# A change to a kernel

A Trainium2 kernel in Tile for eight cores. Each change is traced through the code before it is run; then its result is given, and at the end why.

## The inputs

From the reference program:

~~~python
kernel_name = 'mk_xattn_ffn_d1_seqx_r8_5b2e82'
~~~

The reference program's inputs, by name, type and shape, before any split over the cores:

~~~text
x: bfloat16 [16, 128, 128]
ctx_1024: bfloat16 [16, 128, 128]
L0_xattn_Wq: bfloat16 [128, 128]
L0_xattn_bq: bfloat16 [128]
L0_xattn_Wk: bfloat16 [128, 128]
L0_xattn_bk: bfloat16 [128]
L0_xattn_Wv: bfloat16 [128, 128]
L0_xattn_bv: bfloat16 [128]
L0_xattn_Wo: bfloat16 [128, 128]
L0_xattn_bo: bfloat16 [128]
L0_ffn_w1: bfloat16 [4, 128, 512]
L0_ffn_b1: bfloat16 [4, 512]
L0_ffn_w2: bfloat16 [4, 512, 128]
L0_ffn_b2: bfloat16 [4, 128]
L0_ffn_wr: bfloat16 [128, 4]
L0_ffn_br: bfloat16 [4]
~~~

## The kernel

This version passes the check below.

~~~python
import numpy as np
import concourse.bass as bass
import concourse.tile as tile
from concourse import mybir
from concourse.libnrt import PhysicalAddress, get_dma_mask_from_physical, logical_to_physical_core_id
BF = mybir.dt.bfloat16
F32 = mybir.dt.float32
ALU = mybir.AluOpType
ACT = mybir.ActivationFunctionType
AX = mybir.AxisListType
ET = mybir.EngineType
R8 = float(1.0 / np.sqrt(8.0))
EPS = 1e-5
def _bf16_terms(x, n):
    r = []
    for _ in range(n):
        b = np.float32(np.sqrt(max(x, 0.0)))
        b = (b.view(np.uint32) & np.uint32(0xFFFF0000)).view(np.float32)
        r.append(float(b))
        x -= float(b) ** 2
    return r
EPS3 = _bf16_terms(128 * EPS, 3)
def input_shard_spec():
    sh = (("core_a", "core_b", "hbm"), None, None)
    return {"x": sh, "ctx_1024": sh}
def _bc(ap, axis, n):
    a = ap.unsqueeze(axis)
    shape = list(a.shape)
    shape[axis] = n
    return a.broadcast_to(shape)
def kernel(tc, ins, outs):
    nc = tc.nc
    out = outs[0]
    g = lambda n: ins[n]
    with (
        tc.sbuf_pool(name="sb", bufs=1) as sb,
        tc.psum_pool(name="ps", bufs=2) as ps,
    ):
        with tc.manual_schedule(engines={ET.Activation, ET.DVE, ET.PE, ET.SP, ET.Pool}):
            o_sb = body(tc, nc, g, sb, ps)
        got = nc.dram_tensor("gathered", [8, 2, 128, 128], BF, kind="Internal")
        mark = nc.dram_tensor("mark", [1, 1], BF, kind="Internal")
        halves = [got[:, b, :, :] for b in range(2)]
        res = out[:, :, :].rearrange("(r b) s d -> b r s d", b=2)
        with tc.collective(replica_groups=[list(range(8))], shared_outs=halves, sems=2) as cc:
            for arm in tc.SwitchCoreId([ET.Pool, ET.SP]):
                rank = arm.logical % 8
                root = [logical_to_physical_core_id(arm.logical - rank + r, arm.node_id_4, trn_type="TRN2") for r in range(8)]
                to = PhysicalAddress.from_phys(root[0], node_id=arm.node_id_4)
                mask = get_dma_mask_from_physical(int(arm) % 128, root[0])
                for b in range(2):
                    cc.remote_dma(got[rank, b, :, :], o_sb[b][:], remote_sem=cc.sems[b], pid=to.pnc, routing_id=to.rid, dma_engine_mask=mask)
                if rank == 0:
                    nc.sync.dma_start(out=mark[:, :], in_=o_sb[1][0:1, 0:1])
                    for b in range(2):
                        total = sum(get_dma_mask_from_physical(p, root[0]).bit_count() for p in root)
                        cc.wait_inc(cc.sems[b], total, acquire=[halves[b]])
                        nc.sync.dma_start(out=res[b], in_=halves[b])
def body(tc, nc, g, sb, ps):
    V, S, PE, GP = nc.vector, nc.scalar, nc.tensor, nc.gpsimd
    def T(shape, name, dt=BF):
        return sb.tile(shape, dt, name=name)
    def P(tag, name, dt=F32):
        return ps.tile([128, 512 if dt == F32 else 1024], dt, name=name, tag=tag)
    def mm(o, l, r, start=False, stop=True):
        PE.matmul(o, l, r, start=start, stop=stop, skip_group_check=True)
    x_sb, c_sb = T([128, 2, 128], "x_sb"), T([128, 2, 128], "c_sb")
    wq, wk, wv, wo = (T([128, 128], n) for n in ("wq", "wk", "wv", "wo"))
    w1, w2 = T([128, 4, 512], "w1"), T([128, 4, 4, 128], "w2")
    w1r, w1c = T([128, 4, 512], "w1r"), T([128, 4, 512], "w1c")
    wr, wrr, wrd = T([128, 4], "wr"), T([128, 4], "wrr"), T([128, 4], "wrd", F32)
    wrh, wrl = T([128, 4], "wrh"), T([128, 4], "wrl")
    bqk = T([128, 2], "bqk")
    bor, xb = T([128, 128], "bor"), T([128, 2, 128], "xb", F32)
    epr = T([128, 4], "epr")
    b1T = T([128, 4, 4], "b1T")
    b2p, bvp = T([128, 128], "b2p"), T([128, 128], "bvp")
    D = nc.sync.dma_start
    D(out=wq[:], in_=g("L0_xattn_Wq")[:, :])
    S.dma_start(out=c_sb[:], in_=g("ctx_1024")[:, :, :].rearrange("b s d -> s b d"))
    D(out=x_sb[:], in_=g("x")[:, :, :].rearrange("b s d -> s b d"))
    S.dma_start(out=wk[:], in_=g("L0_xattn_Wk")[:, :])
    D(out=bqk[:, 1:2], in_=g("L0_xattn_bk")[:].unsqueeze(1))
    D(out=bqk[:, 0:1], in_=g("L0_xattn_bq")[:].unsqueeze(1))
    S.preload_act_table_set("natural_log_exp_and_others")
    sh = T([128, 160], "sh")
    ident = sh[:, 15:143]
    blk = T([128, 16], "blk")
    msk = T([128, 16, 32], "msk")
    kte, kto = T([128, 2, 144], "kte"), T([128, 2, 144], "kto")
    row0p = T([128, 144], "row0p")
    row0 = row0p[:, 15:143]
    cTp = T([128, 2, 144], "cTp")
    cT = cTp[:, :, 15:143]
    gb, gbp = T([128, 4, 4], "gb"), T([128, 16, 4], "gbp")
    nmk = T([128, 4, 4, 4], "nmk")
    one, cen = T([128, 4], "one"), T([128, 128], "cen")
    lg = T([128, 2, 8], "lg", F32)
    mhalf, eps, ve = T([128, 1], "mhalf", F32), T([128, 1], "eps", F32), T([128, 2], "ve", F32)
    zz = T([128, 128], "zz")
    xT2 = T([128, 2, 128], "xT2")
    V.memset(zz[:], 0.0)
    V.memset(sh[:], 0.0)
    V.memset(blk[:], 1.0)
    V.memset(msk[:], 0.0)
    V.memset(eps[:], EPS)
    V.memset(kte[:], 0.0)
    V.memset(kto[:], 0.0)
    V.memset(bvp[:], 0.0)
    V.memset(row0p[:], 0.0)
    V.memset(row0p[0:1, 15:143], 1.0)
    V.memset(cTp[:], 0.0)
    V.memset(xT2[:], 1.0)
    GP.affine_select(out=sh[:], in_=sh[:], pattern=[[-1, 160]], compare_op=ALU.not_equal, fill=1.0, base=15, channel_multiplier=1)
    GP.affine_select(out=blk[:], in_=blk[:], pattern=[[-8, 16]], compare_op=ALU.is_ge, fill=0.0, base=0, channel_multiplier=1)
    GP.affine_select(out=blk[:], in_=blk[:], pattern=[[8, 16]], compare_op=ALU.is_ge, fill=0.0, base=7, channel_multiplier=-1)
    GP.affine_select(out=msk[:], in_=msk[:], pattern=[[-1, 16], [0, 32]], compare_op=ALU.is_ge, fill=-1.0e30, base=0, channel_multiplier=1)
    GP.memset(one[:], 1.0)
    GP.memset(nmk[:], 1.0)
    GP.affine_select(out=nmk[:], in_=nmk[:], pattern=[[1, 4], [0, 4], [-1, 4]], compare_op=ALU.not_equal, fill=0.0, base=0, channel_multiplier=0)
    GP.tensor_scalar(out=cen[:], in0=ident, scalar1=-1.0 / 128, scalar2=None, op0=ALU.add)
    blkq = T([128, 16], "blkq")
    GP.tensor_scalar(out=blkq[:], in0=blk[:], scalar1=bqk[:, 0:1], scalar2=R8, op0=ALU.mult, op1=ALU.mult)
    GP.memset(mhalf[:], -0.5)
    GP.memset(wrl[:], 0.0)
    GP.memset(lg[:], -1.0e30)
    GP.memset(b2p[:], 0.0)
    GP.memset(epr[:], 0.0)
    for i, e in enumerate(EPS3):
        GP.memset(epr[0:1, i:i + 1], e)
    D(out=wv[:], in_=g("L0_xattn_Wv")[:, :])
    D(out=bvp[0:1, :], in_=g("L0_xattn_bv")[:].unsqueeze(0))
    w1d = g("L0_ffn_w1")[:, :, :].rearrange("e d h -> d e h")
    w1rd = g("L0_ffn_w1")[:, 127, :].unsqueeze(0).broadcast_to([128, 4, 512])
    D(out=wo[:], in_=g("L0_xattn_Wo")[:, :])
    D(out=bor[:], in_=g("L0_xattn_bo")[:].unsqueeze(0).broadcast_to([128, 128]))
    D(out=w1[:, 0:2, :], in_=w1d[:, 0:2, :])
    D(out=w1r[:, 0:2, :], in_=w1rd[:, 0:2, :])
    D(out=w1[:, 2:4, :], in_=w1d[:, 2:4, :])
    D(out=w1r[:, 2:4, :], in_=w1rd[:, 2:4, :])
    with nc.allow_non_contiguous_dma("2048 biases"):
        D(out=b1T[:], in_=g("L0_ffn_b1")[:, :].rearrange("e (p j) -> p e j", j=4))
    D(out=w1c[127:128, :, :], in_=g("L0_ffn_b1")[:, :].unsqueeze(0))
    D(out=w2[:], in_=g("L0_ffn_w2")[:, :, :].rearrange("e (h j) d -> h e j d", j=4))
    D(out=wr[:], in_=g("L0_ffn_wr")[:, :])
    D(out=wrr[:], in_=g("L0_ffn_wr")[127, :].unsqueeze(0).broadcast_to([128, 4]))
    D(out=wrh[127:128, :], in_=g("L0_ffn_br")[:].unsqueeze(0))
    D(out=b2p[0:4, :], in_=g("L0_ffn_b2")[:, :])
    ws = T([128, 1], "ws", F32)
    wqc = T([128, 128], "wqc")
    V.tensor_reduce(out=ws[:], in_=wq[:], axis=AX.X, op=ALU.add)
    V.scalar_tensor_tensor(out=wqc[:], in0=ws[:].broadcast_to([128, 128]), scalar=-1.0 / 128, in1=wq[:], op0=ALU.mult, op1=ALU.add)
    xT = T([128, 2, 128], "xT")
    wkT, wvT, wqT = (T([128, 128], n) for n in ("wkT", "wvT", "wqT"))
    woTb = T([128, 257], "woTb")
    woT = woTb[:, 0:256].rearrange("p (c d) -> p c d", c=2)
    boc = woTb[:, 256:257]
    st1 = T([128, 2, 6], "st1", F32)
    mv1 = T([128, 2, 2], "mv1", F32)
    ln1 = T([128, 2], "ln1", F32)
    std1, rst1 = T([128, 2], "std1", F32), T([128, 2], "rst1", F32)
    dmy = P("o", "dmy")
    def warm(n, t):
        for _ in range(n):
            mm(t[:, 384:512], zz[:], zz[:], start=True)
    warm(23, dmy)
    cT_p = P("tr", "cT_p", BF)
    for b in range(2):
        PE.transpose(cT_p[:, b * 128:(b + 1) * 128], c_sb[:, b, :], ident)
    V.tensor_copy(cT, cT_p[:, 0:256].rearrange("p (b s) -> p b s", b=2))
    wq_p = P("tr", "wq_p", BF)
    PE.transpose(wq_p[:, 0:128], wqc[:], ident)
    S.copy(wqT[:], wq_p[:, 0:128])
    xT_p = P("o", "xT_p", BF)
    for b in range(2):
        PE.transpose(xT_p[:, b * 128:(b + 1) * 128], x_sb[:, b, :], ident)
    V.tensor_copy(xT[:].rearrange("p b s -> p (b s)"), xT_p[:, 0:256])
    wk_p = P("o", "wk_p", BF)
    PE.transpose(wk_p[:, 0:128], wk[:], ident)
    S.copy(wkT[:], wk_p[:, 0:128])
    for b in range(2):
        V.bn_stats(out=st1[:, b, :], in_=x_sb[:, b, :])
    q_p, k_p = [P("s", "q_p0"), P("s", "q_p1")], [P("h", "k_p0e"), P("h", "k_p0o"), P("o", "k_p1")]
    qT = T([128, 2, 128], "qT")
    warm(3, q_p[0])
    mm(q_p[0][:, 0:128], wqT[:], xT[:, 0, :], start=True)
    for i in range(2):
        mm(k_p[i][:, 0:128], wkT[:], cTp[:, 0, 15:143], start=True)
    mm(k_p[2][:, 0:128], wkT[:], cTp[:, 1, 15:143], start=True)
    mm(q_p[1][:, 0:128], wqT[:], xT[:, 1, :], start=True)
    V.tensor_scalar(out=kte[:, 0, 15:143], in0=k_p[0][:, 0:128], scalar1=bqk[:, 1:2], scalar2=None, op0=ALU.add)
    for b in range(2):
        V.bn_aggr(out=mv1[:, b, :], in_=st1[:, b, :])
    S.mul(qT[:, 0, :], q_p[0][:, 0:128], R8)
    S.activation(kte[:, 1, 15:143], k_p[2][:, 0:128], ACT.Identity, bias=bqk[:, 1:2])
    S.activation(kto[:, 0, 14:142], k_p[1][:, 0:128], ACT.Identity, bias=bqk[:, 1:2])
    pr = [T([128, 16, 128], f"pr{b}") for b in range(2)]
    sc = [None, None]
    def qk_mul(b, r, u0, n, eng=V):
        base = (kte, kto)[r][:, b, 2 * u0:2 * u0 + 128]
        src = bass.AP(tensor=base.tensor, offset=base.offset, ap=[base.ap[0], [2, n], [1, 128]])
        o = pr[b][:].rearrange("p (u r) s -> p r u s", r=2)[:, r, u0:u0 + n, :]
        eng.tensor_tensor(out=o, in0=_bc(qT[:, b, :], 1, n), in1=src, op=ALU.mult)
    def qk_mm(b, r, u0, n):
        if sc[b] is None:
            sc[b] = P("s", f"sc{b}")
        for u in range(u0, u0 + n):
            w = 2 * u + r
            mm(sc[b][:, w * 16:w * 16 + 16], pr[b][:, w, :], blk[:], start=(w == 0), stop=False)
    dg = T([128, 2, 128], "dg")
    kb = T([128, 32], "kb")
    kbw = T([128, 2, 256], "kbw")
    v = T([128, 2, 128], "v")
    cbo = T([128, 1], "cbo", F32)
    def w1_sub(eng, e, lo=0, hi=512):
        eng.tensor_tensor(out=w1c[0:127, e, lo:hi], in0=w1[0:127, e, lo:hi], in1=w1r[0:127, e, lo:hi], op=ALU.subtract)
    def wr_sub():
        GP.tensor_tensor(out=wrd[0:127, :], in0=wr[0:127, :], in1=wrr[0:127, :], op=ALU.subtract)
        GP.tensor_copy(wrh[0:127, :], wrd[0:127, :])
        GP.tensor_tensor(out=wrl[0:127, :], in0=wrd[0:127, :], in1=wrh[0:127, :], op=ALU.subtract)
    qk_mul(0, 0, 0, 8)
    qk_mul(0, 1, 0, 4)
    kb_p = P("tr", "kb_p")
    kbw_p = P("o", "kbw_p")
    def kbw_ev(b):
        S.copy(kbw[:, b, :].rearrange("p (w h) -> p w h", h=16), kbw_p[:].rearrange("p (w b h) -> p b w h", b=2, h=16)[:, b])
    vs = [T([128, 4, 128], f"vs{b}") for b in range(2)]
    vs_p = [None, None]
    bv_dh = bvp[:].rearrange("o (h d) -> o d h", d=8)
    def vs_bias(b, tag, w0, w1_):
        if vs_p[b] is None:
            vs_p[b] = P(tag, f"vs_p{b}")
        for w in range(w0, w1_):
            mm(vs_p[b][:, w * 128:(w + 1) * 128], row0p[:, w:w + 128], bv_dh, start=(w == 0), stop=False)
    def vs_mm(b):
        for w in range(4):
            mm(vs_p[b][:, w * 128:(w + 1) * 128], cTp[:, b, w:w + 128], wvT[:])
    def vs_ev(b):
        S.copy(vs[b][:].rearrange("p w c -> p (w c)"), vs_p[b][:])
    def fill(n, t):
        for _ in range(n):
            mm(t[:, 384:512], zz[:], zz[:])
    mm(kbw_p[:], ident, msk[:].rearrange("p w c -> p (w c)"), start=True, stop=False)
    mm(kb_p[:, 0:16], kte[:, 0, 15:143], blkq[:], start=True, stop=False)
    mm(kb_p[:, 16:32], kte[:, 1, 15:143], blkq[:])
    S.activation(ln1[:], mv1[:, :, 1], ACT.Ln, bias=eps[:])
    S.copy(kb[:], kb_p[:, 0:32])
    S.activation(std1[:], ln1[:], ACT.Exp, scale=0.5)
    wv_p = P("h", "wv_p", BF)
    PE.transpose(wv_p[:, 0:128], wv[:], ident)
    for w in range(16):
        mm(kbw_p[:, w * 32:(w + 1) * 32], sh[:, w:w + 128], kb[:], stop=(w == 15))
    S.mul(qT[:, 1, :], q_p[1][:, 0:128], R8)
    S.activation(kto[:, 1, 14:142], k_p[2][:, 0:128], ACT.Identity, bias=bqk[:, 1:2])
    V.tensor_scalar(out=dg[:, 0, :], in0=ident, scalar1=std1[:, 0:1], scalar2=None, op0=ALU.mult)
    qk_mul(0, 1, 4, 4)
    S.copy(wvT[:].rearrange("p (d h) -> p h d", d=8), wv_p[:, 0:128].rearrange("p (h d) -> p h d", d=8))
    wop = T([128, 128], "wop")
    GP.tensor_copy(wop[:].rearrange("o (d h) -> o d h", d=8), wo[:].rearrange("o (h d) -> o d h", d=8))
    GP.tensor_tensor(out=xb[:], in0=x_sb[:], in1=_bc(bor[:], 1, 2), op=ALU.add)
    qk_mul(1, 1, 4, 4, GP)
    w1_sub(GP, 0)
    kbw_ev(0)
    qk_mul(1, 0, 0, 8)
    qk_mm(0, 0, 0, 8)
    S.activation(rst1[:], ln1[:], ACT.Exp, scale=-0.5)
    qk_mm(0, 1, 0, 4)
    qk_mm(0, 1, 4, 4)
    mm(sc[0][:, 0:256], dg[:, 0, :], kbw[:, 0, :], stop=False)
    wo_p = P("o", "wo_p")
    mm(wo_p[:, 0:128], wop[:], ident, start=True)
    mm(wo_p[:, 128:256], wop[:], cen[:])
    mm(wo_p[:, 256:257], bor[:], ident[:, 0:1])
    vs_bias(0, "h", 0, 1)
    kbw_ev(1)
    S.copy(woTb[:], wo_p[:, 0:257])
    vs_bias(0, "h", 1, 4)
    vs_mm(0)
    qk_mm(1, 0, 0, 8)
    nm = T([128, 2, 16], "nm")
    a = [T([128, 16, 16], f"a{b}") for b in range(2)]
    ash = [T([128, 16, 16], f"ash{b}") for b in range(2)]
    def maxes(b):
        V.tensor_reduce(out=nm[:, b, :], in_=sc[b][:, 0:256].rearrange("p (w h) -> p h w", w=16), axis=AX.X, op=ALU.max, negate=True)
        mm(sc[b][:, 0:256], ident, _bc(nm[:, b, :], 1, 16))
        S.activation(a[b][:].rearrange("p w h -> p (w h)"), sc[b][:, 0:256], ACT.Exp, scale=rst1[:, b:b + 1])
    def shifts(b, w0, n):
        ap_ = P("tr", f"ash_p{b}{w0}")
        for k in range(n):
            w = w0 + k
            mm(ap_[:, k * 16:k * 16 + 16], sh[:, 30 - w:158 - w], a[b][:, w, :], start=(k == 0), stop=(k == n - 1))
        S.copy(ash[b][:, w0:w0 + n, :].rearrange("p w h -> p (w h)"), ap_[:, 0:n * 16])
    sm_p = [None]
    def sums(b):
        if sm_p[0] is None:
            sm_p[0] = P("h", "sm_p")
        for w in range(16):
            mm(sm_p[0][:, b * 16:(b + 1) * 16], ident, a[b][:, w, :], start=(w == 0), stop=(w == 15))
    maxes(0)
    pv = [T([128, 16, 128], f"pv{b}") for b in range(2)]
    o_p = [None, None]
    def av(b, w0, n):
        V.tensor_tensor(
            out=pv[b][:, w0:w0 + n, :].rearrange("p w (d h) -> p w d h", h=16),
            in0=_bc(v[:, b, :].rearrange("p (d h) -> p d h", h=16), 1, n) if w0 else vs[b][:, 0:n, :].rearrange("p w (d h) -> p w d h", h=16),
            in1=_bc((ash if w0 else a)[b][:, w0:w0 + n, :], 2, 8), op=ALU.mult)
    def av_mm(b, w0, n):
        if o_p[b] is None:
            o_p[b] = P("o", f"o_p{b}")
        for w in range(w0, w0 + n):
            mm(o_p[b][:, 0:128], pv[b][:, w, :], sh[:, w:w + 128] if w0 else ident, start=(w == 0), stop=(w == 15))
    v_p = P("o", "v_p")
    for b in range(2):
        mm(v_p[:, b * 128:(b + 1) * 128], row0, bv_dh, start=(b == 0), stop=False)
    for b in range(2):
        mm(v_p[:, b * 128:(b + 1) * 128], cTp[:, b, 15:143], wvT[:])
    mm(v_p[:, 256:257], cen[:], boc)
    vs_ev(0)
    qk_mul(1, 1, 0, 4)
    V.tensor_scalar(out=dg[:, 1, :], in0=ident, scalar1=std1[:, 1:2], scalar2=None, op0=ALU.mult)
    V.tensor_copy(v[:].rearrange("p b c -> p (b c)"), v_p[:, 0:256])
    qk_mm(1, 1, 0, 8)
    mm(sc[1][:, 0:256], dg[:, 1, :], kbw[:, 1, :], stop=False)
    w1_sub(GP, 1)
    vs_bias(1, "h", 0, 4)
    shifts(0, 4, 4)
    shifts(0, 8, 8)
    S.copy(cbo[:], v_p[:, 256:257])
    maxes(1)
    av(0, 0, 4)
    vs_mm(1)
    sums(0)
    av_mm(0, 0, 4)
    sm, rc = T([128, 2, 16], "sm", F32), T([128, 2, 128], "rc")
    rT = T([128, 2, 128], "rT", F32)
    oT = T([128, 2, 128], "oT")
    x2_p, x2T_p = [None, None], [None, None]
    sq, rst2 = T([128, 131], "sq"), T([128, 2], "rst2")
    x2, x2T = T([128, 2, 128], "x2", F32), T([128, 2, 128], "x2T", F32)
    def ln_act(b):
        S.activation(sm[:, b, :], sm_p[0][:, b * 16:(b + 1) * 16], ACT.Ln)
    def recip_act(b):
        S.activation(rc[:, b, :].rearrange("p (d h) -> p d h", h=16), _bc(sm[:, b, :], 1, 8), ACT.Exp, scale=-1.0)
    s_gp = [None, None]
    def sums_gp(b):
        src, n = a[b], 8
        while n:
            d = T([128, n, 16], f"sum{b}{n}", F32)
            GP.tensor_tensor(out=d[:], in0=src[:, 0:n, :], in1=src[:, n:2 * n, :], op=ALU.add)
            src, n = d, n // 2
        s_gp[b] = src
    def recip(b):
        V.reciprocal(sm[:, b, :], s_gp[b][:, 0, :])
    def rc_bc(b):
        GP.tensor_copy(rc[:, b, :].rearrange("p (d h) -> p d h", h=16), _bc(sm[:, b, :], 1, 8))
    def r_tr(b, ev):
        t = P("tr", f"rT_p{b}")
        mm(t[:, 0:128], rc[:, b, :], ident, start=True)
        ev(rT[:, b, :], t[:, 0:128])
    def norm(b):
        V.tensor_tensor(out=oT[:, b, :], in0=o_p[b][:, 0:128], in1=rT[:, b, :], op=ALU.mult)
    def x2c_seed(b):
        t = x2_p[b] = P("s", f"x2_p{b}")
        mm(t[:, 0:128], xT[:, b, :], cen[:], start=True, stop=False)
        mm(t[:, 0:128], boc.broadcast_to([128, 128]), cen[:], stop=False)
        mm(t[:, 128:131], row0, epr[:, 0:3], stop=False)
    def x2T_seed(b):
        t = x2T_p[b] = P("tr", f"x2T_p{b}")
        mm(t[:, 0:128], cen[:], xT[:, b, :], start=True, stop=False)
    def x2c_mm(b):
        mm(x2_p[b][:, 0:128], oT[:, b, :], woT[:, 1, :])
        mm(x2T_p[b][:, 0:128], woT[:, 1, :], oT[:, b, :])
    def ln2_stats(b):
        S.activation(sq[:], x2_p[b][:, 0:131], ACT.Square, scale=float(1.0 / np.sqrt(128.0)), accum_out=ve[:, b:b + 1])
        GP.tensor_tensor(out=rst2[:, b:b + 1], in0=ve[:, b:b + 1], in1=mhalf[:], op=ALU.pow)
    def x2T_ev(b):
        if b == 0:
            S.activation(x2T[:, b, :], x2T_p[b][:, 0:128], ACT.Identity, bias=cbo[:])
        else:
            V.tensor_scalar(out=x2T[:, b, :], in0=x2T_p[b][:, 0:128], scalar1=cbo[:], scalar2=None, op0=ALU.add)
    rb_p = [None, None]
    def x2_mm(b, tag):
        t = rb_p[b] = P(tag, f"rb_p{b}")
        mm(t[:, 128:256], oT[:, b, :], woT[:, 0, :], start=True, stop=False)
    def ln2_norm(b):
        mm(rb_p[b][:, 0:128], rst2[:, b:b + 1].broadcast_to([128, 128]), ident, stop=False)
        V.tensor_tensor(out=xT2[0:127, b, :], in0=rb_p[b][0:127, 0:128], in1=x2T[0:127, b, :], op=ALU.mult)
    def x2_add(b):
        V.tensor_tensor(out=x2[:, b, :], in0=rb_p[b][:, 128:256], in1=xb[:, b, :], op=ALU.add)
    RT = T([128, 4], "RT")
    top, hs = T([128, 2, 8], "top", F32), T([128, 2], "hs", F32)
    hm = T([128, 2, 4], "hm", F32)
    th, gt = T([128, 2, 4], "th", F32), T([128, 2, 4], "gt", F32)
    def router_mm(b, t):
        l_p = t[:, 256 + 4 * b:260 + 4 * b]
        mm(l_p, xT2[:, b, :], wrh[:], stop=False)
        mm(l_p, xT2[:, b, :], wrl[:])
        return l_p
    def router_max(b):
        V.max(out=top[:, b, :], in_=lg[:, b, :])
    def router(b):
        V.tensor_scalar(out=hs[:, b:b + 1], in0=top[:, b, 0:1], scalar1=top[:, b, 1:2], scalar2=-0.5, op0=ALU.add, op1=ALU.mult)
        V.tensor_scalar(out=hm[:, b, :], in0=lg[:, b, 0:4], scalar1=top[:, b, 1:2], scalar2=0.5, op0=ALU.is_ge, op1=ALU.mult)
    def gates(b):
        S.activation(th[:, b, :], lg[:, b, 0:4], ACT.Tanh, bias=hs[:, b:b + 1])
    def gates_mul(b):
        V.scalar_tensor_tensor(out=gt[:, b, :], in0=th[:, b, :], scalar=1.0, in1=hm[:, b, :], op0=ALU.add, op1=ALU.mult)
    yv = {}
    hT = [[T([128, 512], f"hT{b}{e}") for e in range(4)] for b in range(2)]
    acc = T([128, 2, 128], "acc", F32)
    o_sb = [T([128, 128], f"o_sb{b}") for b in range(2)]
    w1j = w1c[:].rearrange("d e (p j) -> d e j p", j=4)
    h_ps = {}
    def gelu(b, e):
        S.activation(hT[b][e][:], h_ps[b, e][:], ACT.Gelu)
    def hw1(b, e, tag, act=True):
        h_p = h_ps[b, e] = P(tag, f"h{b}{e}")
        for j in range(4):
            mm(h_p[:, j * 128:(j + 1) * 128], w1j[:, e, j, :], xT2[:, b, :], start=(j == 0), stop=(j == 3))
        if act:
            gelu(b, e)
    def yseed(b, es, tag):
        t = P(tag, f"y_p{b}{es[0]}")
        for k, e in enumerate(es):
            yv[b, e] = t[:, k * 128:(k + 1) * 128]
            mm(yv[b, e], RT[:, e:e + 1].broadcast_to([128, 128]), ident, start=(k == 0), stop=False)
    def yw2(b, e):
        for j in range(4):
            mm(yv[b, e], hT[b][e][:, j * 128:(j + 1) * 128], w2[:, e, j, :], stop=(j == 3))
    def combine(b, e):
        V.scalar_tensor_tensor(
            out=o_sb[b][:] if e == 3 else acc[:, b, :], in0=yv[b, e], scalar=gt[:, b, e:e + 1],
            in1=x2[:, b, :] if e == 0 else acc[:, b, :], op0=ALU.mult, op1=ALU.add)
    ln_act(0)
    vs_ev(1)
    sums_gp(1)
    av(0, 4, 4)
    av(0, 8, 4)
    av(0, 12, 4)
    av(1, 0, 4)
    shifts(1, 4, 4)
    recip_act(0)
    shifts(1, 8, 8)
    av_mm(0, 4, 4)
    S.preload_act_table(ACT.Gelu)
    av_mm(0, 8, 4)
    av(1, 4, 4)
    r_tr(0, V.tensor_copy)
    av_mm(0, 12, 4)
    av(1, 8, 4)
    norm(0)
    recip(1)
    rc_bc(1)
    av(1, 12, 4)
    w1_sub(V, 3)
    x2c_seed(0)
    x2T_seed(0)
    av_mm(1, 0, 4)
    av_mm(1, 4, 4)
    x2c_mm(0)
    av_mm(1, 8, 4)
    ln2_stats(0)
    S.activation(gb[:], b1T[:], ACT.Gelu)
    r_tr(1, S.copy)
    x2T_ev(0)
    x2_mm(0, "h")
    x2c_seed(1)
    av_mm(1, 12, 4)
    V.tensor_tensor(out=gbp[:], in0=_bc(gb[:].rearrange("p e j -> p (e j)"), 2, 4), in1=nmk[:].rearrange("p e j f -> p (e j) f"), op=ALU.mult)
    w1_sub(V, 2)
    c_p = P("o", "c_p")
    def c_mm(k0, k1):
        for k in range(k0, k1):
            mm(c_p[:, 0:4], w2[:, k // 4, k % 4, :], gbp[:, k, :], stop=(k == 15))
    norm(1)
    mm(c_p[:, 0:4], b2p[:], one[:], start=True, stop=False)
    c_mm(0, 3)
    ln2_norm(0)
    wr_sub()
    c_mm(3, 16)
    x2T_seed(1)
    x2c_mm(1)
    x2T_ev(1)
    V.tensor_copy(RT[:], c_p[:, 0:4])
    x2_add(0)
    ln2_stats(1)
    hw1(0, 0, "h")
    x2_mm(1, "tr")
    l0 = router_mm(0, rb_p[1])
    V.tensor_copy(lg[:, 0, 0:4], l0)
    hw1(0, 1, "s")
    router_max(0)
    router(0)
    yseed(0, (0,), "o")
    yseed(0, (1,), "o")
    yseed(0, (2,), "tr")
    hw1(0, 2, "h", False)
    gates(0)
    gelu(0, 2)
    ln2_norm(1)
    hw1(0, 3, "s")
    yw2(0, 0)
    gates_mul(0)
    l1 = router_mm(1, rb_p[1])
    V.tensor_copy(lg[:, 1, 0:4], l1)
    router_max(1)
    combine(0, 0)
    router(1)
    hw1(1, 0, "h")
    gates(1)
    yw2(0, 1)
    combine(0, 1)
    x2_add(1)
    hw1(1, 2, "s", False)
    hw1(1, 1, "h")
    gelu(1, 2)
    yw2(0, 2)
    gates_mul(1)
    combine(0, 2)
    yseed(1, (0,), "o")
    yseed(1, (2,), "s")
    yseed(1, (1,), "o")
    yw2(1, 0)
    combine(1, 0)
    hw1(1, 3, "h")
    yw2(1, 1)
    combine(1, 1)
    yseed(0, (3,), "tr")
    yw2(0, 3)
    combine(0, 3)
    yseed(1, (3,), "tr")
    yw2(1, 2)
    combine(1, 2)
    yw2(1, 3)
    combine(1, 3)
    return o_sb
~~~

## The check

Each version is built for the chip and then run in the instruction-level simulator with its race detector on. The run must end, and the outputs must be finite and agree with the reference within bounds. A version can fail by a data race, a semaphore race, a deadlock, NaN or inf, wrong values, a read of memory that it has not written, or a refusal by the build. The simulator fills memory that was never written with NaN and refuses most reads of bytes that still belong to an earlier tile. Tile gives a tile its slot at its first write; tiles of one tag take their slots in the order in which the code first writes them, while other ready work may be reordered; a deadlock over slots is found when the kernel is built.

## Change 1, to the kernel above

~~~diff
--- before.py
+++ after.py
@@ -224,7 +224,7 @@
     kbw_p = P("o", "kbw_p")
     def kbw_ev(b):
         S.copy(kbw[:, b, :].rearrange("p (w h) -> p w h", h=16), kbw_p[:].rearrange("p (w b h) -> p b w h", b=2, h=16)[:, b])
-    vs = [T([128, 4, 128], f"vs{b}") for b in range(2)]
+    vs = [T([128, 4, 128], "vs0")]
     vs_p = [None, None]
     bv_dh = bvp[:].rearrange("o (h d) -> o d h", d=8)
     def vs_bias(b, tag, w0, w1_):
@@ -302,13 +302,13 @@
     def av(b, w0, n):
         V.tensor_tensor(
             out=pv[b][:, w0:w0 + n, :].rearrange("p w (d h) -> p w d h", h=16),
-            in0=_bc(v[:, b, :].rearrange("p (d h) -> p d h", h=16), 1, n) if w0 else vs[b][:, 0:n, :].rearrange("p w (d h) -> p w d h", h=16),
-            in1=_bc((ash if w0 else a)[b][:, w0:w0 + n, :], 2, 8), op=ALU.mult)
+            in0=_bc(v[:, b, :].rearrange("p (d h) -> p d h", h=16), 1, n) if w0 or b else vs[b][:, 0:n, :].rearrange("p w (d h) -> p w d h", h=16),
+            in1=_bc((ash if w0 or b else a)[b][:, w0:w0 + n, :], 2, 8), op=ALU.mult)
     def av_mm(b, w0, n):
         if o_p[b] is None:
             o_p[b] = P("o", f"o_p{b}")
         for w in range(w0, w0 + n):
-            mm(o_p[b][:, 0:128], pv[b][:, w, :], sh[:, w:w + 128] if w0 else ident, start=(w == 0), stop=(w == 15))
+            mm(o_p[b][:, 0:128], pv[b][:, w, :], sh[:, w:w + 128] if w0 or b else ident, start=(w == 0), stop=(w == 15))
     v_p = P("o", "v_p")
     for b in range(2):
         mm(v_p[:, b * 128:(b + 1) * 128], row0, bv_dh, start=(b == 0), stop=False)
@@ -322,13 +322,11 @@
     qk_mm(1, 1, 0, 8)
     mm(sc[1][:, 0:256], dg[:, 1, :], kbw[:, 1, :], stop=False)
     w1_sub(GP, 1)
-    vs_bias(1, "h", 0, 4)
     shifts(0, 4, 4)
     shifts(0, 8, 8)
     S.copy(cbo[:], v_p[:, 256:257])
     maxes(1)
     av(0, 0, 4)
-    vs_mm(1)
     sums(0)
     av_mm(0, 0, 4)
     sm, rc = T([128, 2, 16], "sm", F32), T([128, 2, 128], "rc")
@@ -432,23 +430,23 @@
             out=o_sb[b][:] if e == 3 else acc[:, b, :], in0=yv[b, e], scalar=gt[:, b, e:e + 1],
             in1=x2[:, b, :] if e == 0 else acc[:, b, :], op0=ALU.mult, op1=ALU.add)
     ln_act(0)
-    vs_ev(1)
     sums_gp(1)
+    w1_sub(GP, 2, 0, 256)
     av(0, 4, 4)
     av(0, 8, 4)
     av(0, 12, 4)
     av(1, 0, 4)
-    shifts(1, 4, 4)
     recip_act(0)
+    shifts(1, 0, 8)
     shifts(1, 8, 8)
+    r_tr(0, S.copy)
+    S.preload_act_table(ACT.Gelu)
     av_mm(0, 4, 4)
-    S.preload_act_table(ACT.Gelu)
+    av(1, 4, 4)
     av_mm(0, 8, 4)
-    av(1, 4, 4)
-    r_tr(0, V.tensor_copy)
     av_mm(0, 12, 4)
+    norm(0)
     av(1, 8, 4)
-    norm(0)
     recip(1)
     rc_bc(1)
     av(1, 12, 4)
@@ -467,7 +465,6 @@
     x2c_seed(1)
     av_mm(1, 12, 4)
     V.tensor_tensor(out=gbp[:], in0=_bc(gb[:].rearrange("p e j -> p (e j)"), 2, 4), in1=nmk[:].rearrange("p e j f -> p (e j) f"), op=ALU.mult)
-    w1_sub(V, 2)
     c_p = P("o", "c_p")
     def c_mm(k0, k1):
         for k in range(k0, k1):
@@ -480,6 +477,7 @@
     c_mm(3, 16)
     x2T_seed(1)
     x2c_mm(1)
+    w1_sub(V, 2, 256, 512)
     x2T_ev(1)
     V.tensor_copy(RT[:], c_p[:, 0:4])
     x2_add(0)
~~~

### Trace

1. The hunks, in order.
 - `vs` shrinks to one tile, `vs0`; the SBUF tile `vs1` goes.
 - `av`: the `w0` conditions become `w0 or b`, so batch 1 at `w0 = 0` takes `v` and `ash[1]` in place of `vs[1]` and `a[1]`.
 - `av_mm`: batch 1 at `w0 = 0` takes `sh[:, w:w + 128]` in place of `ident`.
 - `vs_bias(1, "h", 0, 4)` and `vs_mm(1)` go: one PSUM tile of tag "h".
 - `vs_ev(1)` goes and `w1_sub(GP, 2, 0, 256)` comes in: w1c, expert 2, columns 0 to 255.
 - `shifts(1, 4, 4)` becomes `shifts(1, 0, 8)`, placed after `recip_act(0)`: tag "tr", `ash[1]` windows 0 to 7.
 - `r_tr(0, ...)` moves up and evacuates on ScalarE; the Gelu preload, `av(1, 4, 4)` and `norm(0)` move.
 - `w1_sub(V, 2)` goes; `w1_sub(V, 2, 256, 512)` comes later.

2. `vs` with one entry. Its remaining uses are `vs_ev(0)`, which writes `vs[b]` with b = 0, and `av(0, 0, 4)`, which reads `vs[0][:, 0:4, :]`. In `av(1, 0, 4)` the conditional expression has `w0 or b` = 1, so Python never evaluates `vs[1]`. No index error arises.

3. The arithmetic for batch 1, windows 0 to 3. The old form multiplied a window-shifted V by unshifted `a` and summed through `ident`. The new one shifts `a` instead, as windows 4 to 15 do. With `sh[p, c] = 1` where c = p + 15, `shifts` takes `sh[:, 30 - w:158 - w]`: at w = 0 the slice is 30:158, so output row j receives a from partition j + 15. `av_mm` at w = 0 takes `sh[:, 0:128]`, which sends partition p to column p + 15. These are inverse moves. Context row j therefore serves query j + 15 at w = 0, and at w = 15 both slices are the identity. Slice 30:158 lies inside 160 columns. The formula is consistent for every w from 0 to 15.

4. Who writes `ash[1]` windows 0 to 3 before the first read? The only writer of `ash` is the last line of `shifts`: `S.copy(ash[b][:, w0:w0 + n, :]..., ap_[:, 0:n * 16])`. The calls with b = 1 are now `shifts(1, 0, 8)` and `shifts(1, 8, 8)`. The order of the printed lines after the change is:
 `av(0, 12, 4)`, `av(1, 0, 4)`, `recip_act(0)`, `shifts(1, 0, 8)`, `shifts(1, 8, 8)`.
 The call `av(1, 0, 4)` stands on a context line, unmoved, ahead of both.

5. Tracing `av(1, 0, 4)`: b = 1, w0 = 0, n = 4. `in0` is `v[:, 1, :]` broadcast over 4 windows, already written by the VectorE copy from `v_p`. `in1` is `_bc((ash if w0 or b else a)[b][:, w0:w0 + n, :], 2, 8)`, that is `ash[1][:, 0:4, :]` broadcast to [128, 4, 8, 16]. At this point no instruction has written any byte of the tile `ash1`. In the version before, this call read `a[1]`, written by the Exp in `maxes(1)`, so its early place was sound then.

6. Could dependency tracking place the later copy ahead of this read? Dependencies follow the order in which the code issues accesses: the multiply is a read with no earlier writer, and the ScalarE copy in `shifts(1, 0, 8)` comes afterwards as a write after a read. The copy must wait for the multiply, not the reverse. The engines are also under `tc.manual_schedule`. Nothing makes the value produced by `shifts(1, 0, 8)` reach the multiply.

7. Does `ash1` share bytes that hold valid data? The pool "sb" has `bufs=1` and each tile has its own name, so `ash1` is a tag of its own, and no earlier tile of that tag exists. Its slot is assigned at its first write, which is the later copy. The read at `av(1, 0, 4)` touches a tile without a written byte. The simulator's memory there holds NaN, or the access is refused as a read of unwritten memory. Had it run on, the NaN products in `pv[1][:, 0:4, :]` would enter `o_p[1]` through `av_mm(1, 0, 4)` and reach `o_sb[1]`.

8. The "h" tag. Allocations around the removal were `vs_p0`, then `vs_p1`, then `sm_p`; now `sm_p` follows `vs_p0` directly, taking the other slot, which `wv_p` held. That one was read long before by the `wvT` copy. `sums(1)` is never called, so `sm_p` columns 0 to 15 have one group, read by `ln_act(0)`. This closes.

9. The "tr" tag with two slots: `ash_p04`, `ash_p08`, `ash_p10`, `ash_p18`, `rT_p0`, `x2T_p0`. Each is evacuated by a ScalarE copy in the same order as its matmuls, so the slot for the third is freed by the copy of the first. `shifts(1, 0, 8)` fills 8 × 16 = 128 columns within one bank. `rT_p0` needs `rc`, which `recip_act(0)` writes on ScalarE before the copies. No cycle appears.

10. `norm(0)` reads `o_p[0]` after `av_mm(0, 12, 4)` and `rT` after `r_tr(0, S.copy)`; both precede it. The Gelu preload follows `recip_act(0)`, the last Exp. Copies and `Ln` before it are unaffected.

11. `w1_sub`: columns 0:256 on GpSimd and 256:512 on VectorE cover expert 2 between them, on partitions 0 to 126, all in SBUF. The first reader is `hw1(0, 2, "h", False)`, after both. Partition 127 still comes from the bias DMA. This closes.

12. Weighing: the shapes, the pool tags and the shift algebra hold. The fault is that `av(1, 0, 4)` reads `ash[1][:, 0:4, :]` before `shifts(1, 0, 8)` writes it, on every schedule. A tile read before any write is forecast to appear as a read of unwritten memory, ahead of any NaN in an output. A deadlock over a slot given only at the later write is a lesser possibility.

Verdict before the run: it reads memory that it has not written, or goes out of bounds (chance of passing: 3 in 100).

### Result

The version read memory that it had not written, or went out of bounds.

~~~text
concourse.bass_interp.WorkerFailure: Worker process crashed during simulation: 1 (exit code 1), 2 (exit code 1), 3 (exit code 1), 4 (exit code 1), 5 (exit code 1), 6 (exit code 1), 7 (exit code 1), 8 (exit code 1)
Worker 1 raised RuntimeError: Attempt to read data for sbuf tensor ash1_367 (id: 73) accessed memory that's uninitialized
(The other workers' errors are in this exception's `raised`, and on stderr.)
~~~

## Trying a fix

Steps 4 to 7 found this fault. The message's `ash1_367` is the tile `ash1`, whose windows 0 to 3 `av(1, 0, 4)` reads too early. A repair must place that multiply behind `shifts(1, 0, 8)`; restoring `a[1]` would break the new alignment.

~~~diff
--- before.py
+++ after.py
@@ -436,7 +436,7 @@
     av(0, 8, 4)
     av(0, 12, 4)
-    av(1, 0, 4)
     recip_act(0)
     shifts(1, 0, 8)
+    av(1, 0, 4)
     shifts(1, 8, 8)
     r_tr(0, S.copy)
~~~

The ScalarE copy in `shifts(1, 0, 8)` now writes windows 0 to 7 before any VectorE read of them, and `av_mm(1, 0, 4)` still follows. The copy needs `a[1]`, `sh` and a "tr" slot freed by an earlier ScalarE copy, and nothing ahead of it on ScalarE, or of its matmuls on PE, waits for the moved multiply, so no cycle forms. No tile or count is added. The remaining risk is a second fault in the moved lines or the rounding of batch 1, which looks small. Chance of passing: 92 in 100.

The patched version passed the check.

The run confirms that the patched version reads no unwritten memory and agrees with the reference; it was not run on a chip. The patch cures the fault and keeps every hunk of change 1. `av(1, 0, 4)`, and the VectorE work queued behind it, now wait for the copy in `shifts(1, 0, 8)`, as the new operand requires. No hunk was tested alone. The code shows no other place to mend.

## Why change 1 failed

The deciding rule is Tile's tracking by access history: a read depends on writes issued before it in the code, and a write issued later can only wait for that read. Before the change, the Exp in `maxes(1)` had already written the operand of this call. On a chip (not run) `pv[1]` windows 0 to 3 would take stale bytes and carry them through `av_mm(1, 0, 4)` into `o_sb[1]`.

The trace in hindsight. Steps 4 to 6 decided it: the single writer of `ash`, the unmoved `av(1, 0, 4)`, and the write after a read that cannot feed it.

Step 9 is loose in one place. It lists the "tr" tiles and says "Each is evacuated by a ScalarE copy"; `x2T_p0` is read by `S.activation(x2T[:, b, :], ...)` with Identity. That is still ScalarE, so the slot argument holds.

The inverse-shift algebra of step 3, the split of `w1_sub` in step 11 and the slot order of "h" and "tr" also stand in the patched version, so its pass in the simulator supports them together. The slot deadlock considered in step 12 did not occur: the simulation was reached.

To carry over. When a change switches an operand to another tile, as from `a[1]` to `ash[1]`, check that every call now reading the new tile stands after the call that first writes those windows, including calls on lines the diff leaves unmoved.
